# A change to a kernel

A Trainium2 kernel in raw Bass. Each change is traced through the code before it is run; then its result is given, and at the end why.

## The inputs

The reference program's inputs, by name, type and shape:

~~~text
x: float32 [3125, 256]
src: int32 [50000]
dst: int32 [50000]
edge_type_8: int32 [50000]
L0_gnn_W: float32 [8, 256, 256]
L0_gnn_W_root: float32 [256, 256]
L0_gnn_bias: float32 [256]
L0_ffn_Wr: float32 [256, 8]
L0_ffn_br: float32 [8]
L0_ffn_ln_g: float32 [8, 256]
L0_ffn_ln_b: float32 [8, 256]
L0_ffn_W1: float32 [8, 256, 1024]
L0_ffn_b1: float32 [8, 1024]
L0_ffn_W2: float32 [8, 1024, 256]
L0_ffn_b2: float32 [8, 256]
~~~

## The kernel

This version passes the check below. Parts that the changes do not touch are left out, as marked.

~~~python
from contextlib import ExitStack
import concourse.bass as bass
from concourse import mybir
P = 128
F32, F16 = mybir.dt.float32, mybir.dt.float16
I32, U32 = mybir.dt.int32, mybir.dt.uint32
ALU = mybir.AluOpType
ACT = mybir.ActivationFunctionType
AX = mybir.AxisListType
ENG = mybir.EngineType
ds = bass.ds
W_SCALE = 64.0
EPS = 1e-5
FAR = 1.0e6
def ceil_div(a, b):
    return -(-a // b)
def wait_from_first(eng, sem, value):
    if not (isinstance(value, int) and value <= 0):
        eng.wait_ge(sem, value)
def build(nc, a, out):
    N, D = a["x"].shape
    E = a["src"].shape[0]
    R = a["L0_gnn_W"].shape[0]
    NX = a["L0_ffn_Wr"].shape[1]
    H = a["L0_ffn_W1"].shape[2]
    NT = ceil_div(N, P)
    LAST = N - (NT - 1) * P
    ET = ceil_div(E, P)
    EC = ceil_div(ET, P)
    KC = D // P
    HC = H // P
    UNROLL = 8
    PAIRS = ET + NT - 1
    PW = ceil_div(PAIRS, UNROLL) * UNROLL
    DUMMY = NT
    ST = (2 * N) // P + NX
    assert PW <= 512 and ST % 2 == 0 and KC == 2 and NT % 2 == 1 and D == 256
    x, src, dst, typ = a["x"], a["src"], a["dst"], a["edge_type_8"]
    TABLE_LAST = -(-LAST // 16) * 16
    y_table = nc.dram_tensor("y_table", (((NT - 1) * P + TABLE_LAST) * R, D), F32).ap()
    counts = nc.dram_tensor("counts", (ET * P,), F32).ap()
    xn_table = nc.dram_tensor("xn_table", (NT * P, D + NX), F32).ap()
    with ExitStack() as whole:
        def sem(name):
            return whole.enter_context(nc.semaphore(name))
        def sb(name, shape, dt, ctx=whole):
            return ctx.enter_context(nc.sbuf_tensor(name, shape, dt))
        def ps(name, ctx, shape=(P, 512), dt=F32):
            return ctx.enter_context(nc.psum_tensor(name, list(shape), dt))
# ... lines 50 to 63 left out
        def link(dve, ins):
            done_steps[0] += 1
            ins.then_inc(steps, 1)
            dve.wait_ge(steps, done_steps[0])
        def inverse_of_root(dve, result, root, value):
            link(dve, nc.vector.reciprocal(result[:], root[:]))
            link(dve, nc.vector.tensor_tensor(result[:], result[:], value[:], ALU.mult))
            link(dve, nc.vector.tensor_tensor(root[:], root[:], result[:], ALU.add))
            link(dve, nc.vector.tensor_scalar(root[:], root[:], 0.5, None, ALU.mult))
            link(dve, nc.vector.reciprocal(result[:], root[:]))
# ... lines 74 to 77 left out
        RING = 32
        w1h = sb("w1h", [P, KC * NX, H], F16)
        RD = R * D
        w1h_f = w1h[:].rearrange("p i h -> p (i h)")
        STASH = NT * 2 * KC * P
# ... lines 83 to 86 left out
        with ExitStack() as s2:
            NY = R * D // 512
            LEFT = NY - 1
            X_GROUPS = ((0, 2), (2, 6), (6, 14), (14, NT))
            MID = 2047.0
            assert N <= 4096 and PAIRS < 2048
            FULL_C = E // (P * P)
            FULL_T = E // P - FULL_C * P
            TAIL = E - (E // P) * P
            FULL_L = E // ET
            TAIL_L = E - FULL_L * ET
            EVEN_L = FULL_L // 16 * 16
# ... lines 99 to 168 left out
            def group_of(t):
                for g, (f, b) in enumerate(X_GROUPS):
                    if t < b:
                        return g, t - f
            def piece(q):
                return slice(q * 512, min((q + 1) * 512, RD))
            with nc.Block() as block:
                @block.sync
                def _(sp):
                    def load_x(g):
                        f, b = X_GROUPS[g]
                        full = min(b, NT - 1)
                        sp.dma_start(xs[:, f:full, :], x[f * P:full * P, :].rearrange("(t p) d -> p t d", p=P)
                                     ).then_inc(x_loaded[g], 16)
                        if b == NT:
                            for n, m in ((0, LAST // 16 * 16), (LAST // 16 * 16, LAST)):
                                sp.dma_start(xs[n:m, NT - 1, :], x[(NT - 1) * P + n:(NT - 1) * P + m, :]).then_inc(x_loaded[g], 16)
                    def load_runs():
                        for t, i in ((run_dst_i, dst), (run_typ_i, typ)):
                            for f, b in ((0, EVEN_L), (EVEN_L, FULL_L)):
                                sp.dma_start(t[f:b, :], i[f * ET:b * ET].rearrange("(p e) -> p e", e=ET)).then_inc(runs_loaded, 16)
                            sp.dma_start(t[FULL_L:FULL_L + 1, 0:TAIL_L], i[FULL_L * ET:E].rearrange("(p e) -> p e", p=1)
                                         ).then_inc(runs_loaded, 16)
                    def bounce_counts():
                        sp.wait_ge(run_cnt_ready, 1)
                        sp.dma_start(counts.rearrange("(p e) -> p e", e=ET), run_cnt[:]).then_inc(counts_stored, 16)
                        sp.wait_ge(counts_stored, 16)
                        sp.dma_start(cnt_f[:, 0:ET // P, :], counts[0:(ET // P) * P * P].rearrange(
                            "(c p e) -> p c e", p=P, e=P)).then_inc(counts_loaded, 16)
                        sp.dma_start(cnt_f[0:ET % P, ET // P, :], counts[(ET // P) * P * P:].rearrange(
                            "(p e) -> p e", e=P)).then_inc(counts_loaded, 16)
# ... lines 200 to 232 left out
                    for q in range(NY):
                        sp.wait_ge(y_right if q == NY - 1 else y_left, NT if q == NY - 1 else LEFT * (NT - 1) + q + 1)
                        sp.dma_start(y_last[:, 2 * q * D:2 * (q + 1) * D],
                                     ystage[0:TABLE_LAST, (NT - 1) % 2, 2 * q:2 * (q + 1), :].rearrange("p r d -> p (r d)")
# ... lines 237 to 270 left out
                def _(pe):
                    nr = raw.shape[0]
                    def turn(t):
                        pe.wait_ge(xn_made, t + 1)
                        for c in range(KC):
                            mm = pe.transpose(p_turn[t % 2][:, c * P:(c + 1) * P], xs[:, t, c * P:(c + 1) * P], ident[:])
                        mm.then_inc(turned, 1)
                    def product(t, q):
                        if t == 0:
                            pe.wait_ge(wg_lo, q + 1)
                        o = p_y[q][:, :]
                        wait_from_first(pe, y_right if q == NY - 1 else y_left, t if q == NY - 1 else LEFT * (t - 1) + q + 1)
                        terms = [(xp, wp, c) for c in range(KC) for xp, wp in ((0, wgh), (0, wgl), (1, wgh))]
                        for n, (xp, wp, c) in enumerate(terms):
                            mm = pe.matmul(o, xt[:, t, xp, c * P:(c + 1) * P], wp[:, c, piece(q)],
                                           start=(n == 0), stop=(n == len(terms) - 1))
                        mm.then_inc(y_made, 1)
                    def pair_columns(parts, made):
                        for k, values in enumerate(parts):
                            for c in range(EC):
                                mm = pe.matmul(p_edge[:, 0:PW], values[:, c, :], pair_hot[:, c, :],
                                               start=(k + c == 0), stop=(k == len(parts) - 1 and c == EC - 1))
                        mm.then_inc(made, 1)
# ... lines 294 to 341 left out
                def _(act):
                    def normalize(t):
                        g, k = group_of(t)
                        act.wait_ge(shift_ready, g + 1)
                        nc.scalar.activation(xs[:, t, :], xs[:, t, :], ACT.Identity, bias=shift[g][:, k:k + 1],
                                             scale=rstd[g][:, k:k + 1]).then_inc(xn_made, 1)
                    def root(g):
                        act.wait_ge(var_ready, g + 1)
                        nc.scalar.activation(std[g][:], var_eps[g][:], ACT.Sqrt).then_inc(root_ready, 1)
                    def weight_hi(q):
                        act.wait_ge(wg_loaded[q], 32 if q < NY else 16)
                        to, source = (wgh[:, :, piece(q)], wg32[:, :, piece(q)]) if q < NY else (wroot[:, 0, :, :], wroot32[:])
                        nc.scalar.activation(to, source, ACT.Copy, scale=W_SCALE).then_inc(wg_hi, 1)
                    def turned_hi(t):
                        act.wait_ge(turned, t + 1)
                        nc.scalar.activation(xt[:, t, 0, :], p_turn[t % 2][:, 0:D], ACT.Copy).then_inc(xt_hi, 1)
                    def evict(t, q):
                        act.wait_ge(y_made, NY * t + (q + 1))
                        nc.scalar.activation(ystage[:, t % 2, 2 * q:2 * q + 2, :],
                                             p_y[q][:, :].rearrange("p (r d) -> p r d", d=D),
                                             ACT.Copy, scale=1.0 / W_SCALE).then_inc(y_left, 1)
# ... lines 363 to 365 left out
                    GB = KC * NX
# ... lines 367 to 393 left out
                def _(dve):
                    V = nc.vector
                    def spread(g):
                        f, b = X_GROUPS[g]
                        dve.wait_ge(x_loaded[g], 16 if b < NT else 48)
                        for t in range(f, b):
                            ins = V.bn_stats(stats[:, t, :], xs[:, t, :])
                        link(dve, ins)
                    def moments(g):
                        f, b = X_GROUPS[g]
                        for t in range(f, b):
                            ins = V.bn_aggr(mv[:, t, :], stats[:, t, :])
                        link(dve, ins)
                        V.tensor_scalar(var_eps[g][:], mv[:, f:b, 1], EPS, None, ALU.add).then_inc(var_ready, 1)
                    def shifts(g):
                        f, b = X_GROUPS[g]
                        dve.wait_ge(root_ready, g + 1)
                        inverse_of_root(dve, rstd[g], std[g], var_eps[g])
                        V.scalar_tensor_tensor(shift[g][:], mv[:, f:b, 0], -1.0, rstd[g][:], ALU.mult, ALU.mult
                                               ).then_inc(shift_ready, 1)
                    def weight_lo(q):
                        dve.wait_ge(wg_hi, q + 1)
                        hi, lo, source = ((wgh[:, :, piece(q)], wgl[:, :, piece(q)], wg32[:, :, piece(q)]) if q < NY else
                                          (wroot[:, 0, :, :], wroot[:, 1, :, :], wroot32[:]))
                        V.scalar_tensor_tensor(lo, source, W_SCALE, hi,
                                               ALU.mult, ALU.subtract).then_inc(wg_lo, 1)
                    def turned_lo(t):
                        dve.wait_ge(xt_hi, t + 1)
                        V.tensor_tensor(xt[:, t, 1, :], p_turn[t % 2][:, 0:D], xt[:, t, 0, :], ALU.subtract
                                        ).then_inc(xt_lo, 1)
                    def evict(t, q):
                        dve.wait_ge(y_made, NY * t + (q + 1))
                        V.tensor_scalar(ystage[:, t % 2, 2 * q:2 * q + 2, :],
                                        p_y[q][:, :].rearrange("p (r d) -> p r d", d=D), 1.0 / W_SCALE,
                                        None, ALU.mult).then_inc(y_right, 1)
# ... lines 429 to 458 left out
                    def pair_hots():
                        for c in range(EC):
                            ins = V.tensor_scalar(before_end[:, c, :], iota_pair[:], end_v[:, c:c + 1], None, ALU.is_lt)
                        link(dve, ins)
                        for c in range(EC):
                            V.scalar_tensor_tensor(pair_hot[:, c, :], iota_pair[:], begin_v[:, c:c + 1],
                                                   before_end[:, c, :], ALU.is_ge, ALU.mult).then_inc(hot_ready, 1)
                    def keep_blocks():
                        dve.wait_ge(off_made, 1)
                        V.tensor_tensor(blk_raw[:], p_edge[:, 0:PW], iota_pair[:], ALU.add).then_inc(blk_kept, 1)
                        dve.wait_ge(blk_kept, 1)
                        link(dve, V.tensor_scalar(blk_f[:], blk_raw[:], float(DUMMY), None, ALU.min))
                        V.tensor_copy(blk[:], blk_f[:])
                    def keep_dst():
                        dve.wait_ge(dst_made, 1)
                        link(dve, V.tensor_scalar(rel_from[:], blk_f[:], -float(P), MID, ALU.mult, ALU.add))
                        V.tensor_tensor(dst_rel[:], rel_from[:], p_edge[:, 0:PW], ALU.add).then_inc(dst_kept, 1)
                    def keep_rows():
                        dve.wait_ge(seg_made, 1)
                        V.tensor_scalar(row_idx[:], p_edge[:, 0:EC * P], MID * R, None, ALU.add).then_inc(row_kept, 1)
                    def keep_tiles():
                        dve.wait_ge(tile_made, 1)
                        V.tensor_scalar(tile_need[:], p_edge[:, 0:PW], 1.0, None, ALU.add).then_inc(tile_kept, 1)
                    def run_marks():
                        dve.wait_ge(runs_loaded, 96)
                        V.memset(same[:, 0:1], 0.0)
                        V.memset(same[:, ET:ET + 1], 0.0)
                        V.tensor_copy(run_typ[:], run_typ_i[:])
                        link(dve, V.tensor_copy(run_dst[:], run_dst_i[:]))
                        V.tensor_tensor(same[:, 1:ET], run_dst[:, 1:ET], run_dst[:, 0:ET - 1], ALU.is_equal)
                        V.tensor_scalar(at_first[:], run_dst[:], run_dst[:, 0:1], None, ALU.is_equal)
                        V.tensor_scalar(at_last[:], run_dst[:], run_dst[:, ET - 1:ET], None, ALU.is_equal)
                        V.tensor_scalar(edge_diag[:, 0, :], ident[:], run_dst[:, 0:1], None, ALU.mult)
                        link(dve, V.tensor_scalar(edge_diag[:, 1, :], ident[:], run_dst[:, ET - 1:ET], None, ALU.mult))
                        V.engine_nop().then_inc(diag_ready, 1)
                    def type_hots():
                        link(dve, V.tensor_tensor(type_hot[:], run_typ[:].unsqueeze(1).to_broadcast([P, R, ET]),
                                                  iota_rel[:].unsqueeze(2).to_broadcast([P, R, ET]), ALU.is_equal))
                    def count_ahead(types):
                        for r in types:
                            ins = V.tensor_tensor_scan(ahead[:, r, :], same[:, 0:ET], type_hot[:, r, :], 0.0, ALU.mult, ALU.add)
                        link(dve, ins)
                    def count_behind(types):
                        for r in types:
                            ins = V.tensor_tensor_scan(behind[:, r, ::-1], same[:, ET:0:-1], type_hot[:, r, ::-1], 0.0,
                                                       ALU.mult, ALU.add)
                        link(dve, ins)
                    def ends_counts():
                        V.tensor_copy(head_cnt[:], behind[:, :, 0])
                        link(dve, V.tensor_copy(tail_cnt[:], ahead[:, :, ET - 1]))
                        V.engine_nop().then_inc(ends_counted, 1)
                    def carry_masks():
                        dve.wait_ge(ends_made, 1)
                        V.scalar_tensor_tensor(from_left[:], p_edge[:, 0:P], run_dst[:, ET - 1:ET], lower[:], ALU.is_equal, ALU.mult)
                        link(dve, V.scalar_tensor_tensor(from_right[:], p_edge[:, P:2 * P], run_dst[:, 0:1], upper[:],
                                                         ALU.is_equal, ALU.mult))
                        V.engine_nop().then_inc(masks_ready, 1)
                    def keep_carried():
                        dve.wait_ge(carried_made, 1)
                        V.tensor_copy(carried[:].rearrange("p a r -> p (a r)"), p_edge[:, 0:2 * R]).then_inc(carried_kept, 1)
                        dve.wait_ge(carried_kept, 1)
                    def add_carried(counts_of, side, here):
                        for r in range(R):
                            ins = V.scalar_tensor_tensor(counts_of[:, r, :], here[:], carried[:, side, r:r + 1],
                                                         counts_of[:, r, :], ALU.mult, ALU.add)
                        link(dve, ins)
                    def own_counts():
                        link(dve, V.tensor_tensor(ahead[:, 0:4, :], ahead[:, 0:4, :], ahead[:, 4:8, :], ALU.add))
                        link(dve, V.tensor_tensor(ahead[:, 0:2, :], ahead[:, 0:2, :], ahead[:, 2:4, :], ALU.add))
                        V.scalar_tensor_tensor(run_cnt[:], ahead[:, 0, :], -1.0, ahead[:, 1, :], ALU.add, ALU.add
                                               ).then_inc(run_cnt_ready, 1)
                    def split_counts():
                        dve.wait_ge(counts_loaded, 32)
                        link(dve, V.tensor_copy(cnt_hi[:], cnt_f[:]))
                        V.tensor_tensor(cnt_lo[:], cnt_f[:], cnt_hi[:], ALU.subtract).then_inc(cnt_split, 1)
                    def weights():
                        dve.wait_ge(cnt_made, 1)
                        link(dve, V.tensor_scalar(cnt_one[:], p_edge[:, 0:PW], 1.0, None, ALU.max))
                        V.reciprocal(weight[:], cnt_one[:])
                    def keep_params():
                        dve.wait_ge(par_turned, 1)
                        V.tensor_copy(params[:], p_edge[:, 0:params.shape[1]]).then_inc(par_kept, 1)
# ... lines 541 to 613 left out
        TG = 5
        NG = NT // TG
        assert NT == TG * NG and NG % 2 == 1 and NG >= 3
        def row_group(t, n, ap):
            return ap[ds(t * P, n * P), :].rearrange("(t p) d -> p t d", p=P)
        x_first = sb("x_first", [P, TG, D], F32)
        x_in_loaded, x_first_loaded = [sem("x_in_loaded0"), sem("x_in_loaded1")], sem("x_first_loaded")
        with ExitStack() as s3:
            UNIT, HOTS, SUMS = 2, 8, 4
            UNITS = RING // UNIT
            AHEAD = 6
            HALF_H = H // 2
            PIECES = 4 * KC * NX
            LO_FROM, LO_EVERY = 6, 5
            ROOT_EVERY = 2
# ... lines 629 to 646 left out
            def w_part(n, part):
                i, half = n // 2 % (KC * NX), n % 2
                if n >= PIECES // 2:
                    return (w1h, w1l)[part][:, i, half * HALF_H:(half + 1) * HALF_H]
                return w2[:, i, half * HC // 4:(half + 1) * HC // 4, part, :]
            def hi_out(n):
                whole = p_hi[n % 2][:, 0:HALF_H]
                return whole if len(w_part(n, 0).shape) == 2 else whole.rearrange("p (q d) -> p q d", d=D)
            def staged(n):
                return wstage[n % 2] if n >= PIECES // 2 else wstage[n % 2].rearrange("p (q d) -> p q d", d=D)
            with nc.Block() as block:
                @block.sync
                def _(sp):
                    for t in range(0, ET, UNIT):
                        n = min(UNIT, ET - t)
                        sp.wait_ge(rows_in[t // UNIT % UNITS], 16 * (UNIT * (t // RING) + n))
                        sp.sem_inc(tiles_in, n)
                @block.gpsimd
                def _(pool):
                    for t in range(ET):
                        if t % UNIT == 0 and t + UNIT > RING:
                            pool.wait_ge(summed, t + UNIT - RING + NT - 1)
                            pool.sem_inc(gather_clear)
                        pool.indirect_dma_start(
                            out=gathered[:, (t + 1) % RING, :], out_offset=None, in_=y_table[:, :],
                            in_offset=bass.IndirectOffsetOnAxis(ap=row_idx[:, t:t + 1], axis=0),
                        ).then_inc(rows_in[t // UNIT % UNITS], 16)
                @block.scalar
                def _(act):
                    def load(n):
                        i, half = n // 2 % (KC * NX), n % 2
                        wait_from_first(act, w_lo, n - 1)
                        if n >= PIECES // 2:
                            source = w1_src[i, :, half * HALF_H:(half + 1) * HALF_H]
                        else:
                            source = w2_src[i, :, half * HC // 4:(half + 1) * HC // 4, :]
                        act.dma_start(staged(n), source).then_inc(w_loaded[n % 2], 16)
# ... lines 684 to 698 left out
                    def tiles_of(p):
                        return nc.values_load_multi_w_load_instructions(
                            tile_need[0:1, p:p + UNROLL], engines=(ENG.PE,), min_val=0, max_val=ET,
                            skip_runtime_bounds_check_because="a tile's number and one")[1]
                    def root(t):
                        wait_from_first(pe, root_kept, t - 1)
                        terms = [(xp, wp, c) for c in range(KC) for xp, wp in ((0, 0), (0, 1), (1, 0))]
                        for n, (xp, wp, c) in enumerate(terms):
                            mm = pe.matmul(p_root[t % 2][:, 0:D], xt[:, t, xp, c * P:(c + 1) * P], wroot[:, wp, c, :],
                                           start=(n == 0), stop=(n == len(terms) - 1))
                        mm.then_inc(root_made, 1)
# ... lines 710 to 723 left out
                def _(dve):
                    V = nc.vector
                    def weigh(p):
                        wait_from_first(dve, summed, p - HOTS + 1)
                        V.tensor_scalar(hot_w[:, p % HOTS, :], iota_row[:], dst_rel[:, p:p + 1], weight[:, p:p + 1],
                                        ALU.is_equal, ALU.mult).then_inc(hots_weighed, 1)
                    def blocks_of(p):
                        return nc.values_load_multi_w_load_instructions(
                            blk[0:1, p:p + UNROLL], engines=(ENG.DVE,), min_val=0, max_val=DUMMY,
                            skip_runtime_bounds_check_because="clamped to DUMMY on chip")[1]
                    def add(p, no):
                        dve.wait_ge(summed, p + 1)
                        wait_from_first(dve, added, p)
                        if p < ROOT_EVERY * NT:
                            dve.wait_ge(root_kept, min(p // ROOT_EVERY + 1, NT))
                        here = acc[:, ds(no, 1), :].rearrange("p a d -> p (a d)")
                        V.tensor_tensor(here, p_sum[p % SUMS][:, 0:D], here, ALU.add).then_inc(added, 1)
                    def weight_lo(n):
                        dve.wait_ge(w_hi_out, n + 1)
                        V.scalar_tensor_tensor(w_part(n, 1), staged(n), W_SCALE, hi_out(n),
                                               ALU.mult, ALU.subtract).then_inc(w_lo, 1)
                    def keep_root(t):
                        dve.wait_ge(root_made, t + 1)
                        wait_from_first(dve, added, ROOT_EVERY * t)
                        V.scalar_tensor_tensor(acc[:, t, :], p_root[t % 2][:, 0:D], 1.0 / W_SCALE, acc[:, t, :],
                                               ALU.mult, ALU.add).then_inc(root_kept, 1)
# ... lines 750 to 769 left out
        PACK, BITS = 7, 3
# ... lines 771 to 773 left out
        with ExitStack() as s4:
            def arr(name, shape, dt=F32):
                return sb(name, [P] + list(shape), dt, s4)
# ... lines 777 to 798 left out
            HALF_N = float(N // 2)
            assert N // 2 + P < 2048
            FREE, LN = 0, NT * NX
# ... lines 802 to 818 left out
            EARLY_T = (NG - 1) * TG
            with nc.Block() as block:
                @block.sync
                def _(sp):
                    def load(g):
                        par = g % 2
                        if g == NG - 1:
                            sp.dma_start(x_in[:, par, 0:TG - 1, :], row_group(g * TG, TG - 1, x)).then_inc(x_in_loaded[par], 16)
                            sp.dma_start(x_in[0:LAST, par, TG - 1, :], x[(NT - 1) * P:N, :]).then_inc(x_in_loaded[par], 16)
                        else:
                            sp.dma_start(x_in[:, par, :, :], row_group(g * TG, TG, x)).then_inc(x_in_loaded[par], 16)
                    load(1)
# ... lines 831 to 850 left out
                def _(pool):
                    imp = dict(allow_small_or_imprecise_dtypes=True)
                    pool.iota(iota_e[:], [[1, NX]], base=0, channel_multiplier=0, **imp).then_inc(iotas_ready, 1)
                    pool.iota(iota_slot[:], [[1, ST]], base=0, channel_multiplier=0, **imp).then_inc(iotas_ready, 1)
                    pool.iota(trash[:], [[0, 1]], base=N + 1, channel_multiplier=1, **imp).then_inc(iotas_ready, 1)
                    pool.memset(ones_h[:], 1.0).then_inc(iotas_ready, 1)
                    pool.affine_select(out=later_h[:], in_=ones[:], compare_op=ALU.is_ge, fill=0.0,
                                       base=0, pattern=[[-1, P]], channel_multiplier=1).then_inc(iotas_ready, 1)
                @block.scalar
                def _(act):
                    def normalize(g, t):
                        nc.scalar.activation(xn[:, g % 2, t, :], acc[:, g * TG + t, :], ACT.Identity,
                                             bias=shift[:, g % 2, t:t + 1], scale=rstd[:, g % 2, 1, t:t + 1]).then_inc(xn_ready, 1)
                    def keep(g, t):
                        n = g * TG + t
                        act.wait_ge(turned, n + 1)
                        wait_from_first(act, tile_logit, n - 3)
                        nc.scalar.activation(xn_t[:, n % 4, :], p_turn[n % 2][:, 0:D], ACT.Copy).then_inc(kept, 1)
                    def root(g):
                        act.wait_ge(var_ready, g + 1)
                        nc.scalar.activation(std[:, g % 2, :, :], var_eps[:, g % 2, :, :], ACT.Sqrt).then_inc(root_ready, 1)
# ... lines 872 to 895 left out
                    def turn(n):
                        pe.wait_ge(xn_ready, n + 1)
                        wait_from_first(pe, kept, n - 1)
                        for c in range(KC):
                            mm = pe.transpose(p_turn[n % 2][:, c * P:(c + 1) * P],
                                              xn[:, n // TG % 2, n % TG, c * P:(c + 1) * P], ident[:])
                        mm.then_inc(turned, 1)
# ... lines 903 to 927 left out
                def _(dve):
                    V = nc.vector
                    BIG = 12582912.0
                    def residual(g):
                        nodes = acc[:, g * TG:(g + 1) * TG, :]
                        if g == 0:
                            dve.wait_ge(x_first_loaded, 16)
                        else:
                            dve.wait_ge(x_in_loaded[g % 2], 16 * ((g - 1) // 2) + (32 if g == NG - 1 else 16))
                        nodes_x = x_in[:, g % 2, :, :] if g > 0 else x_first[:]
                        V.scalar_tensor_tensor(nodes, nodes, 0.0, nodes_x, ALU.max, ALU.add).then_inc(x1_ready, 1)
                    def moments(g):
                        dve.wait_ge(x1_ready, g + 1)
                        for t in range(TG):
                            ins = V.bn_stats(stats[:, t, :], acc[:, g * TG + t, :])
                        link(dve, ins)
                        for t in range(TG):
                            ins = V.bn_aggr(mv[:, g % 2, t, :], stats[:, t, :])
                        link(dve, ins)
                        link(dve, V.tensor_scalar(var_eps[:, g % 2, 0, :], mv[:, g % 2, :, 1], EPS, None, ALU.add))
                        V.scalar_tensor_tensor(var_eps[:, g % 2, 1, :], var_eps[:, g % 2, 0, :], EPS, mv[:, g % 2, :, 1],
                                               ALU.mult, ALU.add).then_inc(var_ready, 1)
# ... lines 950 to 962 left out
                    def logits_of(bank, first, end):
                        n = end - first
                        dve.wait_ge(tile_logit, end)
                        at = logits[:, first:end, :]
                        link(dve, V.tensor_tensor(at, p_logit[bank][:, 0:n * NX].rearrange("p (t e) -> p t e", e=NX),
                                                  stretch[:, first:end].unsqueeze(2).to_broadcast([P, n, NX]), ALU.mult))
                        link(dve, V.tensor_tensor(at, at, br_row[:].unsqueeze(1).to_broadcast([P, n, NX]), ALU.add))
                    def choose(first, end):
                        n = end - first
                        at = slice(first, end)
                        def per_tile(ap):
                            return ap.unsqueeze(2).to_broadcast([P, n, NX])
                        experts = iota_e[:].unsqueeze(1).to_broadcast([P, n, NX])
                        for k, source in enumerate((logits, rest)):
                            link(dve, V.tensor_reduce(top[k][:, at], source[:, at, :], AX.X, ALU.max))
                            link(dve, V.tensor_tensor(lower_than[:, at, :], source[:, at, :], per_tile(top[k][:, at]), ALU.is_lt))
                            link(dve, V.scalar_tensor_tensor(cand[:, at, :], lower_than[:, at, :], 99.0, experts, ALU.mult, ALU.add))
                            link(dve, V.tensor_reduce(which[:, at], cand[:, at, :], AX.X, ALU.min))
                            link(dve, V.tensor_tensor(hot_k[:, k, at, :], experts, per_tile(which[:, at]), ALU.is_equal))
                            if k == 0:
                                link(dve, V.scalar_tensor_tensor(rest[:, at, :], hot_k[:, 0, at, :], -1.0e30, logits[:, at, :],
                                                                 ALU.mult, ALU.add))
                        link(dve, V.tensor_tensor(both[:, at, :], hot_k[:, 0, at, :], hot_k[:, 1, at, :], ALU.add))
                        return V.tensor_tensor(chosen[:, :, at].rearrange("p e t -> p t e"), both[:, at, :], per_tile(valid[:, at]),
                                               ALU.mult)
                    V.memset(not_first[:], 1.0)
                    V.tensor_scalar(valid[:], iota_col[:], float(N), None, ALU.is_lt)
                    V.tensor_scalar(far[:], iota_col[:], float(N), FAR, ALU.is_ge, ALU.mult)
                    link(dve, V.tensor_scalar(tok_c[:], iota_col[:], 1.0 - HALF_N, None, ALU.add))
                    link(dve, V.memset(not_first[:, :, 0:1], 0.0))
                    residual(0)
                    moments(0)
                    for g in range(NG):
                        if g + 1 < NG:
                            residual(g + 1)
                        roots(g)
                        if g + 1 < NG:
                            moments(g + 1)
                    dve.wait_ge(iotas_ready, 5)
                    logits_of(0, 0, EARLY_T)
                    link(dve, choose(0, EARLY_T))
                    logits_of(1, EARLY_T, NT)
                    choose(EARLY_T, NT).then_inc(chosen_ready, 1)
                    link(dve, V.tensor_tensor(gap[:], top[1][:], top[0][:], ALU.subtract))
                    V.engine_nop().then_inc(gap_ready, 1)
                    dve.wait_ge(ranks_ready, 1)
                    flat = NT * NX
                    link(dve, V.tensor_tensor_scan(scan[:].rearrange("p e t -> p (e t)"), not_first[:].rearrange("p e t -> p (e t)"),
                                                   p_tot[:, 0:flat], 0.0, ALU.mult, ALU.add))
                    V.tensor_tensor(place[:], scan[:], p_later[:, 0:flat].rearrange("p (e t) -> p e t", e=NX), ALU.subtract)
                    link(dve, V.tensor_scalar(rounded[:], scan[:, :, NT - 1], 63.5, 1.0 / P, ALU.add, ALU.mult))
                    link(dve, V.tensor_scalar(tiles_f[:], rounded[:], BIG, BIG, ALU.add, ALU.subtract))
                    link(dve, V.tensor_tensor_scan(end_e[:], ones[:, 0:NX], tiles_f[:], 0.0, ALU.mult, ALU.add))
                    link(dve, V.tensor_tensor(begin_e[:], end_e[:], tiles_f[:], ALU.subtract))
                    link(dve, V.scalar_tensor_tensor(place2[:], begin_e[:].unsqueeze(2).to_broadcast([P, NX, NT]), float(P), place[:],
                                                     ALU.mult, ALU.add))
                    link(dve, V.tensor_tensor(place_k[:], place2[:].rearrange("p e t -> p t e").unsqueeze(1).to_broadcast([P, 2, NT, NX]),
                                              hot_k[:], ALU.mult))
                    link(dve, V.tensor_reduce(where[:], place_k[:], AX.X, ALU.add))
                    link(dve, V.tensor_scalar(scaled[:], where[:], -63.5, 1.0 / P, ALU.add, ALU.mult))
                    link(dve, V.tensor_scalar(slot_no[:], scaled[:], BIG, BIG, ALU.add, ALU.subtract))
                    V.scalar_tensor_tensor(slot_row[:], slot_no[:], -float(P), where[:], ALU.mult, ALU.add)
                    link(dve, V.tensor_tensor(slot_tile[:], slot_no[:], far[:].unsqueeze(1).to_broadcast([P, 2, NT]), ALU.add))
                    for u in range(2 * NG):
                        k, tiles = u % 2, slice(u // 2 * TG, (u // 2 + 1) * TG)
                        wait_from_first(dve, hots_used, u - 1)
                        V.tensor_tensor(slot_hot[:, k, :, 0, :], iota_slot[:].unsqueeze(1).to_broadcast([P, TG, ST]),
                                        slot_tile[:, k, tiles].unsqueeze(2).to_broadcast([P, TG, ST]),
                                        ALU.is_equal).then_inc(tile_hots, 1)
                        V.tensor_tensor(row_hot[:, k, :, :], iota_row[:].unsqueeze(1).to_broadcast([P, TG, P]),
                                        slot_row[:, k, tiles].unsqueeze(2).to_broadcast([P, TG, P]), ALU.is_equal
                                        ).then_inc(row_hots, 1)
                        if u == 0:
                            dve.wait_ge(ratio_ready, 1)
                            link(dve, V.tensor_scalar(one_more[:], ratio[:], 1.0, None, ALU.add))
                            link(dve, V.reciprocal(wk[:, 0, :], one_more[:]))
                            link(dve, V.tensor_tensor(wk[:, 1, :], wk[:, 0, :], ratio[:], ALU.mult))
                            V.tensor_tensor(rest, hot_k[:, 1, :, :], wk[:, 1, :].unsqueeze(2).to_broadcast([P, NT, NX]), ALU.mult)
                            link(dve, V.tensor_tensor(both, hot_k[:, 0, :, :], wk[:, 0, :].unsqueeze(2).to_broadcast([P, NT, NX]),
                                                      ALU.mult))
                            V.tensor_tensor(gate, both, rest, ALU.add).then_inc(gate_ready, 1)
                    dve.wait_ge(hots_used, 2 * NG)
                    link(dve, V.tensor_copy(used[:], p_slot[:, 0:ST]))
                    link(dve, V.scalar_tensor_tensor(token[:], used[:], HALF_N, p_slot[:, ST:2 * ST], ALU.mult, ALU.add))
                    V.tensor_scalar(slot_read[:], token[:], -1.0, 0.0, ALU.add, ALU.max)
                    link(dve, V.tensor_scalar(unused[:], used[:], 0.0, trash[:, 0:1], ALU.is_equal, ALU.mult))
                    V.scalar_tensor_tensor(slot_add[:], token[:], -1.0, unused[:], ALU.add, ALU.add)
        with ExitStack() as s5:
            HALF = HC // 2
            rows = sb("rows", [P, 2, D + NX], F32, s5)
            ended, expert_f, expert_c, packed_f = (sb(n, shape, F32, s5) for n, shape in (
                ("ended", [P, ST, NX]), ("expert_f", [P, ST]), ("expert_c", [P, ST]), ("packed_f", [P, ST // PACK])))
            packs_ready = sem("packs_ready")
            gate_now = sb("gate_now", [P, 4], F32, s5)
            gate_kept = sem("gate_kept")
            xe = sb("xe", [P, KC, P], F32, s5)
            xe_h = sb("xe_h", [P, 2, KC, P], F16, s5)
            xe_l = sb("xe_l", [P, 2, KC, P], F16, s5)
            h32 = sb("h32", [P, 2, HALF * P], F32, s5)
            h_h = sb("h_h", [P, 2, H], F16, s5)
            h_l = sb("h_l", [P, 2, H], F16, s5)
            y_lo = sb("y_lo", [P, D], F32, s5)
            y0 = sb("y0", [P, D], F32, s5)
            y = sb("y", [P, 2, D], F32, s5)
            p_x = ps("p_x", s5)
            p_h = [ps(f"p_h{k}", s5) for k in range(2)]
            p_y = [ps(f"p_y5{k}", s5) for k in range(2)]
            issue_clear = sem("issue_clear")
            rows_in = [sem("slot_rows_in0"), sem("slot_rows_in1")]
            y_added = [sem("y_added0"), sem("y_added1")]
            turned, xe_made, xe_hi, xe_ready = sem("turned5"), sem("xe_made"), sem("xe_hi"), sem("xe_ready")
            hidden_made, gelu_done, h_hi, h_ready = sem("hidden_made"), sem("gelu_done"), sem("h_hi"), sem("h_ready")
            y_lo_made = sem("y_lo_made")
            y_made, y_part, y_ready = sem("y_made5"), sem("y_part"), sem("y_ready")
            w1h_f, w1l_f = (w[:].rearrange("p a h -> p (a h)") for w in (w1h, w1l))
            w2_f = w2[:].rearrange("p a q i d -> p (a q i d)")
            def packs_of(engine):
                return nc.values_load_multi_w_load_instructions(
                    packed[0:1, 0:ST // PACK], engines=(engine,), min_val=0, max_val=(1 << (BITS * PACK)) - 1,
                    skip_runtime_bounds_check_because="digits clamped on chip")[1]
            def expert_at(engine, packs, t):
                if not 0 <= t < ST:
                    return None
                return engine.snap((packs[t // PACK] >> (BITS * (t % PACK))) & (NX - 1), min_val=0, max_val=NX - 1)
            def exists(s):
                return not isinstance(s, int) or 0 <= s < ST
            with nc.Block() as block:
                @block.sync
                def _(sp):
                    sp.wait_ge(y_added[0], 16 * (ST // 2))
                    sp.wait_ge(y_added[1], 16 * (ST // 2))
                @block.gpsimd
                def _(pool):
                    def gather(s, half, par):
                        if exists(s):
                            if s >= 2:
                                pool.wait_ge(turned, s - 1)
                                pool.wait_ge(gate_kept, s - 1)
                                pool.sem_inc(issue_clear)
                            pool.indirect_dma_start(
                                out=rows[:, par, :], out_offset=None, in_=xn_table[:, :],
                                in_offset=bass.IndirectOffsetOnAxis(ap=slot_read[:, s:s + 1], axis=0),
                            ).then_inc(rows_in[par], 16)
                    def add_out(s, half, par):
                        if exists(s):
                            pool.wait_ge(y_ready, s + 1)
                            if not (isinstance(s, int) and s == 0):
                                pool.wait_ge(y_added[1 - par], 16 * (half + par))
                            pool.sem_inc(issue_clear)
                            pool.indirect_dma_start(
                                out=out[:, :], out_offset=bass.IndirectOffsetOnAxis(ap=slot_add[:, s:s + 1], axis=0),
                                in_=y[:, par, :], in_offset=None, compute_op=ALU.add,
                            ).then_inc(y_added[par], 16)
                    gather(0, 0, 0)
                    gather(1, 0, 1)
                    for s in range(ST):
                        gather(s + 2, s // 2 + 1, s % 2)
                        add_out(s - 2, s // 2 - 1, s % 2)
                    add_out(ST - 2, (ST - 2) // 2, (ST - 2) % 2)
                    add_out(ST - 1, (ST - 1) // 2, (ST - 1) % 2)
                @block.scalar
                def _(act):
                    def x_hi(s, par):
                        if exists(s):
                            act.wait_ge(xe_made, KC * s + KC)
                            nc.scalar.activation(xe_h[:, par, :, :], xe[:], ACT.Copy).then_inc(xe_hi, 1)
                    def tick(s, par, expert):
                        for k in range(2):
                            act.wait_ge(hidden_made, 2 * s + (k + 1))
                            wait_from_first(act, h_ready, 2 * s - (1 - k))
                            for q in range(HALF):
                                ins = nc.scalar.activation(
                                    h32[:, k, q * P:(q + 1) * P], p_h[k][:, q * P:(q + 1) * P], ACT.Gelu,
                                    bias=params[:, ds(expert * HC + (B10 + k * HALF + q), 1)], scale=1.0 / W_SCALE)
                            ins.then_inc(gelu_done, 1)
                            if k == 0:
                                x_hi(s + 1, 1 - par)
                                after = expert_at(act, packs, s + 1)
                            act.wait_ge(gelu_done, 2 * s + (k + 1))
                            wait_from_first(act, y_made, s - 1)
                            nc.scalar.activation(h_h[:, par, k * HALF * P:(k + 1) * HALF * P], h32[:, k, :], ACT.Copy).then_inc(h_hi, 1)
                        return after
                    act.wait_ge(packs_ready, 1)
                    packs = packs_of(ENG.Activation)
                    expert = expert_at(act, packs, 0)
                    x_hi(0, 0)
                    for s in range(ST):
                        expert = tick(s, s % 2, expert)
                @block.tensor
                def _(pe):
                    def turn(s, half, par):
                        if exists(s):
                            pe.wait_ge(rows_in[par], 16 * half + 16)
                            for c in range(KC):
                                mm = pe.transpose(p_x[:, c * P:(c + 1) * P], rows[:, par, c * P:(c + 1) * P], ident[:])
                            mm.then_inc(turned, 1)
                    w1_at = [pe.alloc_register(f"w1_at{k}") for k in range(2)]
                    w2_at = [pe.alloc_register(f"w2_at{k}") for k in range(2)]
                    def find_expert(packs, s):
                        if exists(s):
                            shift = BITS * (s % PACK)
                            pe.reg_alu(w1_at[s % 2], packs[s // PACK], shift, ALU.arith_shift_right)
                            pe.reg_alu(w1_at[s % 2], w1_at[s % 2], NX - 1, ALU.bitwise_and)
                            pe.reg_alu(w2_at[s % 2], w1_at[s % 2], HC * 2 * D, ALU.mult)
                            pe.reg_alu(w1_at[s % 2], w1_at[s % 2], KC * H, ALU.mult)
                    def up(s, par, w1_now, hc):
                        k, q = divmod(hc, HALF)
                        if hc == 0:
                            wait_from_first(pe, gelu_done, 2 * s - 1)
                        if hc == HALF:
                            wait_from_first(pe, h_ready, 2 * s)
                        for c in range(KC):
                            at = ds(w1_now + (c * H + hc * P), P)
                            for n, (wp, xp) in enumerate(((w1h_f, xe_h), (w1h_f, xe_l), (w1l_f, xe_h))):
                                mm = pe.matmul(p_h[k][:, q * P:(q + 1) * P], wp[:, at], xp[:, par, c, :],
                                               start=(c + n == 0), stop=(c == KC - 1 and n == 2))
                        if q == HALF - 1:
                            mm.then_inc(hidden_made, 1)
                    def down(s, par, w2_now, hc):
                        if hc == 0:
                            pe.wait_ge(h_ready, 2 * s + 1)
                            wait_from_first(pe, y_part, s - 1)
                        at = w2_now + hc * 2 * D
                        pe.matmul(p_y[par][:, 0:2 * D], h_h[:, par, hc * P:(hc + 1) * P], w2_f[:, ds(at, 2 * D)],
                                  start=(hc == 0), stop=False)
                        mm = pe.matmul(p_y[par][:, 0:D], h_l[:, par, hc * P:(hc + 1) * P], w2_f[:, ds(at, D)],
                                       start=False, stop=(hc == HC - 1))
                        if hc == HC - 1:
                            mm.then_inc(y_made, 1)
                    def tick(s, half, par):
                        w1_now = pe.snap(w1_at[par], min_val=0, max_val=(NX - 1) * KC * H)
                        w2_now = pe.snap(w2_at[1 - par], min_val=0, max_val=(NX - 1) * HC * 2 * D) if s > 0 else None
                        pe.wait_ge(xe_ready, s + 1)
                        for hc in range(HC):
                            if hc == HALF // 2:
                                turn(s + 1, half + par, 1 - par)
                            up(s, par, w1_now, hc)
                            if s > 0:
                                down(s - 1, 1 - par, w2_now, hc)
                            if hc == HC - 3:
                                find_expert(packs, s + 1)
                    pe.wait_ge(packs_ready, 1)
                    packs = packs_of(ENG.PE)
                    find_expert(packs, 0)
                    turn(0, 0, 0)
                    for s in range(ST):
                        tick(s, s // 2, s % 2)
                    w2_last = pe.snap(w2_at[(ST - 1) % 2], min_val=0, max_val=(NX - 1) * HC * 2 * D)
                    for hc in range(HC):
                        if hc == HALF:
                            pe.wait_ge(h_ready, 2 * ST)
                        down(ST - 1, (ST - 1) % 2, w2_last, hc)
                @block.vector
                def _(dve):
                    V = nc.vector
                    def apply_ln(s, par, expert):
                        if exists(s):
                            dve.wait_ge(turned, s + 1)
                            wait_from_first(dve, xe_ready, s)
                            V.tensor_copy(gate_now[:, s % 4:s % 4 + 1], rows[:, par, ds(expert + D, 1)]).then_inc(gate_kept, 1)
                            for c in range(KC):
                                V.tensor_scalar(xe[:, c, :], p_x[:, c * P:(c + 1) * P], params[:, ds(expert * KC + (G0 + c), 1)],
                                                params[:, ds(expert * KC + (B0 + c), 1)], ALU.mult, ALU.add).then_inc(xe_made, 1)
                    def x_lo(s, par):
                        if exists(s):
                            dve.wait_ge(xe_hi, s + 1)
                            V.tensor_tensor(xe_l[:, par, :, :], xe[:], xe_h[:, par, :, :], ALU.subtract).then_inc(xe_ready, 1)
                    def weigh(s, half, par, expert):
                        if exists(s):
                            dve.wait_ge(y_made, s + 1)
                            if s == 0:
                                dve.wait_ge(b2_loaded, 16)
                            wait_from_first(dve, y_ready, s)
                            V.scalar_tensor_tensor(y_lo[:], p_y[par][:, D:2 * D], 1.0 / W_SCALE,
                                                   b2_rows[:, ds(expert, 1), :].rearrange("p a d -> p (a d)"),
                                                   ALU.mult, ALU.add).then_inc(y_lo_made, 1)
                            dve.wait_ge(y_lo_made, s + 1)
                            V.scalar_tensor_tensor(y0[:], p_y[par][:, 0:D], 1.0 / W_SCALE, y_lo[:],
                                                   ALU.mult, ALU.add).then_inc(y_part, 1)
                            dve.wait_ge(y_part, s + 1)
                            wait_from_first(dve, y_added[par], 16 * half)
                            V.tensor_scalar(y[:, par, :], y0[:], gate_now[:, s % 4:s % 4 + 1], None, ALU.mult).then_inc(y_ready, 1)
                    def hidden_lo(s, par, k):
                        dve.wait_ge(h_hi, 2 * s + (k + 1))
                        at = slice(k * HALF * P, (k + 1) * HALF * P)
                        V.tensor_tensor(h_l[:, par, at], h32[:, k, :], h_h[:, par, at], ALU.subtract).then_inc(h_ready, 1)
                    def tick(s, half, par, before, after):
                        apply_ln(s + 1, 1 - par, after)
                        x_lo(s + 1, 1 - par)
                        hidden_lo(s, par, 0)
                        weigh(s - 1, half - 1 + par, 1 - par, before)
                        then = expert_at(dve, packs, s + 2)
                        hidden_lo(s, par, 1)
                        return then
                    link(dve, V.tensor_tensor(ended[:], end_e[:].unsqueeze(1).to_broadcast([P, ST, NX]),
                                              iota_slot[:].unsqueeze(2).to_broadcast([P, ST, NX]), ALU.is_le))
                    link(dve, V.tensor_reduce(expert_f[:], ended[:], AX.X, ALU.add))
                    link(dve, V.tensor_scalar(expert_c[:], expert_f[:], float(NX - 1), None, ALU.min))
                    digits = expert_c[:].rearrange("p (g k) -> p g k", k=PACK)
                    link(dve, V.tensor_copy(packed_f[:], digits[:, :, PACK - 1]))
                    for k in range(PACK - 2, -1, -1):
                        link(dve, V.scalar_tensor_tensor(packed_f[:], packed_f[:], float(NX), digits[:, :, k], ALU.mult, ALU.add))
                    V.tensor_copy(packed[:], packed_f[:]).then_inc(packs_ready, 1)
                    dve.wait_ge(packs_ready, 1)
                    packs = packs_of(ENG.DVE)
                    before, expert, after = None, expert_at(dve, packs, 0), expert_at(dve, packs, 1)
                    apply_ln(0, 0, expert)
                    x_lo(0, 0)
                    for s in range(ST):
                        then = tick(s, s // 2, s % 2, before, after)
                        before, expert, after = expert, after, then
                    weigh(ST - 1, (ST - 1) // 2, (ST - 1) % 2, before)
def kernel(**inputs):
    import numpy as np
    import concourse.bacc as bacc
    from concourse.bass_utils import run_bass_kernel_spmd as run
    nc = bacc.Bacc("TRN2", target_bir_lowering=False, num_devices=1)
    arrays, aps = {}, {}
    for name, value in inputs.items():
        value = np.ascontiguousarray(value)
        arrays[f"in_{name}"] = value
        aps[name] = nc.dram_tensor(f"in_{name}", value.shape, mybir.dt.from_np(value.dtype), kind="ExternalInput").ap()
    n, d = inputs["x"].shape
    out = nc.dram_tensor("out_0", (n + P, d), F32, kind="ExternalOutput").ap()
    build(nc, aps, out)
    result = run(nc, [arrays], core_ids=[0]).results[0]["out_0"]
    return result[:n]
~~~

## The check

Each version is built for the chip and then run in the instruction-level simulator with its race detector on. The run must end, and the outputs must be finite and agree with the reference within bounds. A version can fail by a data race, a semaphore race, a deadlock, NaN or inf, wrong values, a read of memory that it has not written, or a refusal by the build. The simulator fills memory that was never written with NaN and refuses most reads of bytes that still belong to an earlier tile. The race detector takes semaphore waits and drains, with what follows from them, as order. Queue order serves between TensorE's matmuls and transposes, except in the row-tile case below; on another engine it does not order a compute instruction's write after an earlier compute instruction's read, whatever the distance. It also counts as data races, when nothing orders them, two engines on one PSUM bank and 32-partition quadrant, reads included; two matmuls from different row tiles of one tiling mode into one bank and quadrant; and two Pool instructions in which different Q7 cores both read or both write the same 16 partitions, the cores being counted from each operand's start partition. A wait on an engine's compute instruction covers its earlier compute instructions. Most reads of SBUF or PSUM bytes last written under another tensor's name are refused, padding included.

## Change 1, to the kernel above

~~~diff
--- before.py
+++ after.py
@@ -1167,8 +1167,6 @@
                             pe.reg_alu(w1_at[s % 2], w1_at[s % 2], KC * H, ALU.mult)
                     def up(s, par, w1_now, hc):
                         k, q = divmod(hc, HALF)
-                        if hc == 0:
-                            wait_from_first(pe, gelu_done, 2 * s - 1)
                         if hc == HALF:
                             wait_from_first(pe, h_ready, 2 * s)
                         for c in range(KC):
@@ -1179,9 +1177,6 @@
                         if q == HALF - 1:
                             mm.then_inc(hidden_made, 1)
                     def down(s, par, w2_now, hc):
-                        if hc == 0:
-                            pe.wait_ge(h_ready, 2 * s + 1)
-                            wait_from_first(pe, y_part, s - 1)
                         at = w2_now + hc * 2 * D
                         pe.matmul(p_y[par][:, 0:2 * D], h_h[:, par, hc * P:(hc + 1) * P], w2_f[:, ds(at, 2 * D)],
                                   start=(hc == 0), stop=False)
@@ -1192,7 +1187,10 @@
                     def tick(s, half, par):
                         w1_now = pe.snap(w1_at[par], min_val=0, max_val=(NX - 1) * KC * H)
                         w2_now = pe.snap(w2_at[1 - par], min_val=0, max_val=(NX - 1) * HC * 2 * D) if s > 0 else None
-                        pe.wait_ge(xe_ready, s + 1)
+                        if s == 0:
+                            pe.wait_ge(xe_ready, 1)
+                        else:
+                            pe.wait_ge(h_ready, 2 * s - 1)
                         for hc in range(HC):
                             if hc == HALF // 2:
                                 turn(s + 1, half + par, 1 - par)
@@ -1208,6 +1206,7 @@
                     for s in range(ST):
                         tick(s, s // 2, s % 2)
                     w2_last = pe.snap(w2_at[(ST - 1) % 2], min_val=0, max_val=(NX - 1) * HC * 2 * D)
+                    pe.wait_ge(h_ready, 2 * ST - 1)
                     for hc in range(HC):
                         if hc == HALF:
                             pe.wait_ge(h_ready, 2 * ST)
~~~

### Trace

1. Hunks in order.
 - `up`: drops `wait_from_first(pe, gelu_done, 2 * s - 1)` at hc 0. Touches bank `p_h[0]`.
 - `down`: drops `h_ready >= 2s+1` and `y_part >= s-1` at hc 0. Touches `h_h`, `h_l`, `p_y[par]`.
 - PE `tick`: `xe_ready >= s+1` remains only for s = 0 (value 1). Other trips wait `h_ready >= 2s-1`. Touches `xe_h`, `xe_l`, `p_x`.
 - Tail: adds `h_ready >= 2*ST-1` before the last `down` loop.

2. Order of increments on Vector. The prologue runs `apply_ln(0)`, then `x_lo(0)`. Tick s runs `apply_ln(s+1)`, `x_lo(s+1)`, `hidden_lo(s,0)` (h_ready 2s+1), `weigh(s-1)`, `hidden_lo(s,1)` (h_ready 2s+2). So h_ready = 2s-1 comes from `hidden_lo(s-1,0)` in Vector tick s-1. Only Vector increments `h_ready`, one at a time, so no other increment can meet the wait. By the check's rule, a wait on that instruction covers all earlier Vector instructions. Scalar/Vector queues are strict FIFO in the Trainium skill's TensorE page.

3. Removed `gelu_done`. Does `up(s)` at hc 0 overwrite `p_h[0]` while Scalar still reads it for s-1? The last reader is the GELU of (s-1, k=0), which brings gelu_done to 2s-1. Scalar then does `act.wait_ge(gelu_done, 2 * s + (k + 1))`, which for s-1 and k=0 is 2s-1, before the copy giving h_hi 2s-1. `hidden_lo(s-1,0)` waits for that h_hi. For s=1: GELU gives gelu_done 1, h_hi 1, h_ready 1, PE tick 1. The chain consists of explicit waits, so the bank is free.

4. Second hidden bank. `p_h[1]` still has `wait_from_first(pe, h_ready, 2 * s)` at hc = HALF. `up` precedes `down` in the loop, so this also covers `down(s-1)` reading the second halves of `h_h` and `h_l` (h_ready 2s).

5. Removed `xe_ready`. Are `xe_h` and `xe_l` complete when `up(s)` reads them? `x_lo(s)` sits in Vector tick s-1, ahead of `hidden_lo(s-1,0)`. At s=1, Vector tick 0 issues `apply_ln(1)`, `x_lo(1)`, `hidden_lo(0,0)`; h_ready 1 covers `xe_l[1]`. `x_lo` itself waited `xe_hi >= s+1`, so Scalar's `xe_h` follows. At s=ST-1, `x_lo(ST-1)` is in tick ST-2 and the wait is 2*ST-3, from that same tick. At s=0, `xe_ready >= 1` stands.

6. The removed wait had another duty: `turn(s+1)` writes `p_x` inside tick s, after `apply_ln(s)` has read it. `apply_ln(s)` is earlier than `x_lo(s)` in Vector tick s-1, so h_ready 2s-1 covers it. At s=0, xe_ready 1 covers `apply_ln(0)` before `turn(1)`. The `rows` buffer is guarded separately by `rows_in` and by Pool's waits on `turned` and `gate_kept`.

7. Removed waits in `down`. Within tick s the call is `down(s-1)`, whose old demands were h_ready 2s-1 and y_part s-2. The first is exactly the new tick wait. For the second, the earlier reader of `p_y[(s-1)%2]` is `weigh(s-3)`, issued in Vector tick s-2. That precedes `hidden_lo(s-1,0)` in tick s-1. At s=3, `down(2)` writes `p_y[0]`; `weigh(0)` ran in Vector tick 1, and h_ready 5 comes from tick 2. The possible trap, `weigh(s-2)` coming after `hidden_lo(s-1,0)`, concerns the other bank, `p_y[s%2]`.

8. Tail. `down(ST-1)` needs h_ready 2*ST-1 and y_part ST-2. `weigh(ST-3)` is in Vector tick ST-2, before the increment to 2*ST-1 in tick ST-1. The wait at `hc == HALF` for 2*ST remains.

9. Does the earlier, stronger wait close a cycle? PE tick s now needs `hidden_lo(s-1,0)` before any `up(s)`. That needs hidden_made 2s-1 and turned s+1, both from PE tick s-1; xe_made 2s+2, which follows from turned; and y_made s-2, from `down(s-3)` in PE tick s-2. The older `weigh(s-3)` needs y_made s-2 and `y_added`. Pool's adds depend on earlier y_ready, and gathers on `turned` and `gate_kept`. None needs `up(s)` or `down(s-1)`. At s=1 everything comes from PE tick 0. No cycle forms. The tail wait needs hidden_made 2*ST-1, from tick ST-1.

10. Write-back hazards on other engines. Scalar overwriting `xe_h` for s+1 first waits hidden_made 2s+1, past `up(s-1)`. Scalar overwriting `h_h` waits y_made s-1, past `down(s-2)`. `hidden_lo` follows h_hi. These waits are untouched. Registers are snapped before the wait, as printed, and written only by PE.

11. Weighing. No removed edge lacks a replacement, no operand or shape changes, and the cost is only PE idle time. The riskiest new access is `up(s)` reading `xe_l` and `turn(s+1)` overwriting `p_x` on the strength of `h_ready`; it is closed by `x_lo(s + 1, 1 - par)` standing before `hidden_lo(s, par, 0)` in Vector's `tick`. The forecast is a pass.

Verdict before the run: it passes the check (chance of passing: 95 in 100).

### Result

The version passed the check. It also gave the right result on a Trainium2 chip.

## Why change 1 passed

A near version failed with a data race:

~~~text
RaceCondition: Single-core race (core 0)
READ(h_h) without proper synchronization with prior op WRITE(h_h) which is Activation instruction #1051, but this READ is only synchronized with Activation instructions through #1046.
Prior Instruction I-21899 : ACT Activation wait:S[y_made5]>=54 out=[dt.float16@h_h_set+1024:[[2048, 128], [1, 512]]] in=[dt.float32@h32_set:[[1024, 128], [1, 512]], 0, 1, 0] func=ActivationFunctionType.Copy  update:S[h_hi]++1
[cut]
~~~

From that version to this one:

~~~diff
--- before.py
+++ after.py
@@ -1178,6 +1178,4 @@
                             mm.then_inc(hidden_made, 1)
                     def down(s, par, w2_now, hc):
-                        if hc == 0:
-                            wait_from_first(pe, y_part, s - 1)
                         at = w2_now + hc * 2 * D
                         pe.matmul(p_y[par][:, 0:2 * D], h_h[:, par, hc * P:(hc + 1) * P], w2_f[:, ds(at, 2 * D)],
@@ -1190,6 +1188,8 @@
                         w1_now = pe.snap(w1_at[par], min_val=0, max_val=(NX - 1) * KC * H)
                         w2_now = pe.snap(w2_at[1 - par], min_val=0, max_val=(NX - 1) * HC * 2 * D) if s > 0 else None
-                        pe.wait_ge(xe_ready, s + 1)
-                        wait_from_first(pe, h_ready, 2 * s - 1)
+                        if s == 0:
+                            pe.wait_ge(xe_ready, 1)
+                        else:
+                            pe.wait_ge(h_ready, 2 * s - 1)
                         for hc in range(HC):
                             if hc == HALF // 2:
@@ -1207,4 +1207,5 @@
                         tick(s, s // 2, s % 2)
                     w2_last = pe.snap(w2_at[(ST - 1) % 2], min_val=0, max_val=(NX - 1) * HC * 2 * D)
+                    pe.wait_ge(h_ready, 2 * ST - 1)
                     for hc in range(HC):
                         if hc == HALF:
~~~

The change lets one `h_ready` count stand for several removed waits. The deciding rule is the check's: a wait on an engine's compute instruction covers its earlier compute instructions. In Vector's `tick`, `apply_ln(s + 1, ...)` and `x_lo(s + 1, ...)` precede `hidden_lo(s, par, 0)`. So `h_ready >= 2*s - 1` covers `xe_l`, the read of `p_x`, and `weigh(s-3)` on the bank that `down(s-1)` reuses. Through `h_hi` it also covers Scalar's GELU on `p_h[0]`.

The easiest place to break is the tail. `down(ST - 1, ...)` has no enclosing tick, so the tick's wait never reaches it. `pe.wait_ge(h_ready, 2 * ST - 1)` keeps it right.

The near version had no wait in `down` for `h_ready` and lacked that tail line. Its message names an Activation write with `y_made5` >= 54, so s = 55, at offset +1024 (par 1) from `h32_set` at 0 (k = 0). The read was ordered only through #1046, while the write is #1051. The gap of five fits four GELUs and the copy of a last trip, where `x_hi(s + 1)` issues nothing. ST = 56, by `ST = (2 * N) // P + NX`. The latest Vector instruction that the PE had waited on, through `h_ready >= 2*ST - 2` at `hc == HALF`, reaches only the previous trip's copy; the `y_part` wait that the near version kept in `down` reaches no further.

The trace in hindsight. The forecast was right. Steps 7 and 8 decided it: step 7 shows that the tick's wait is exactly what `down(s-1)` demanded of `h_ready` and that it covers the `y_part` demand too, and step 8 covers the last `down`, where the near version broke. Step 9's deadlock question is settled by the completed run, in the simulator and on the chip. No step rested on left-out lines or a guess. Step 8 was brief: it did not show that without the new line the PE would hold only `h_ready` 2*ST-2.

To carry over. When waits move from a pipelined helper into the loop tick that calls it, check each call of the helper outside the loop, such as the final drain, for a wait of its own. For every removed wait, find how the kept count covers it: by an earlier instruction of the engine that raises the count, or by a wait which that engine made on another engine.
